# A change to a kernel

A Trainium2 kernel in raw Bass. Each change is traced through the code before it is run; then its result is given, and at the end why.

## The kernel

This version passes the check below. Parts that the changes do not touch are left out, as marked.

~~~python
from contextlib import ExitStack
import numpy as np
import concourse.bass as bass
from concourse import mybir
P = 128
T = 2048
D = 256
TILES = T // P
CH = D // P
S2 = 1601
KT = (S2 + P - 1) // P
LAST = S2 - (KT - 1) * P
H = 16
W = D // H
F = 1024
FT = F // P
BANK = 512
QB = T // BANK
HG = 4
GROUPS = H // HG
EPS = 1e-5
QMAX = 127.0
TINY = 1e-5
ROUND = 12582912.0
# ... lines 25 to 27 left out
C_ROW = MASK_ROW + 3
ROWS = C_ROW + 2
# ... lines 30 to 32 left out
I32 = mybir.dt.int32
# ... lines 34 to 38 left out
class Steps:
    def __init__(self, engine, sem):
        self.engine, self.sem, self.n = engine, sem, 0
# ... lines 42 to 45 left out
    def need(self, n):
        self.engine.wait_ge(self.sem, n)
    def then(self, instruction):
        self.need(self.mark(instruction))
def build(nc, x, ctx_in, mask, wa, wx, bx, w1, w2, cw, cb, cos, sin, out):
    with ExitStack() as whole:
        def sb(stack, name, shape, dt=F32):
            return stack.enter_context(nc.sbuf_tensor(name, shape, dt))
        def ps(stack, name, shape, dt=F32):
            return stack.enter_context(nc.psum_tensor(name, shape, dt))
# ... lines 56 to 61 stand in the diff
        w2q = sb(whole, "w2q", [P, FT, D], BF16)
        wmean = sb(whole, "wmean", [P, 2])
        wmean_inv = sb(whole, "wmean_inv", [P, 2])
        cw_sb = sb(whole, "cw_sb", [P, FT, 3])
        cb_sb = sb(whole, "cb_sb", [P, FT])
        stats = sb(whole, "stats", [P, TILES, 6])
        meanvar = sb(whole, "meanvar", [P, TILES, 2])
# ... lines 69 to 74 stand in the diff
        v_steps = Steps(nc.vector, dve_own)
        p_steps = Steps(nc.gpsimd, pool_own)
        a_steps = Steps(nc.scalar, act_own)
        PER = TILES // QB
        def norm_stats(dve, var_ready, loaded=None):
            for c in range(QB):
                if loaded:
                    dve.wait_ge(loaded[c], 16)
                for t in range(c * PER, (c + 1) * PER):
                    n = v_steps.mark(nc.vector.bn_stats(stats[:, t, :], x_sb[:, t, :]))
                v_steps.need(n)
                for t in range(c * PER, (c + 1) * PER):
                    n = v_steps.mark(nc.vector.bn_aggr(meanvar[:, t, :], stats[:, t, :]))
                v_steps.need(n)
                part = slice(c * PER, (c + 1) * PER)
                nc.vector.tensor_scalar(var_eps[:, part], meanvar[:, part, 1], EPS, None, ALU.add).then_inc(var_ready, 1)
        def norm_root(act, var_ready, std_ready):
            for c in range(QB):
                part = slice(c * PER, (c + 1) * PER)
                act.wait_ge(var_ready, c + 1)
                nc.scalar.activation(std[:, part], var_eps[:, part], ACT.Sqrt).then_inc(std_ready, 1)
        def norm_apply(dve, std_ready, normed, normed_ready):
            for c in range(QB):
                part = slice(c * PER, (c + 1) * PER)
# ... lines 99 to 103 left out
        def transpose_group(pe, src, bank, c, t0):
            for t in range(PER):
                last = nc.tensor.transpose(bank[:, t * P:(t + 1) * P], src[:, t0 + t, c * P:(c + 1) * P], ident[:])
            return last
        with ExitStack() as attn:
# ... lines 109 to 114 left out
            with ExitStack() as st:
                normed = sb(st, "normed1", [P, TILES, D])
                normedT = sb(st, "normedT1", [P, CH, T])
# ... lines 118 to 124 left out
                tp = [ps(st, f"tp1_{i}", [P, BANK]) for i in range(2)]
# ... lines 126 to 128 left out
                x_loaded = [sem(f"x_loaded{c}") for c in range(QB)]
# ... lines 130 to 136 left out
                tp_full = sem("tp1_full")
                tp_copied = sem("tp1_copied")
# ... lines 139 to 147 left out
                def _(sp):
                    for c in range(QB):
                        sp.dma_start(x_sb[:, c * PER:(c + 1) * PER, :],
# ... lines 151 to 156 stand in the diff
                    act.dma_start(w1f[:].rearrange("p (c f) -> p c f", c=CH), w1).then_inc(ffn_loaded, 16)
                    act.dma_start(w2f[:].rearrange("p (c f) -> p c f", c=FT), w2).then_inc(ffn_loaded, 16)
                    act.dma_start(cw_sb[:], cw).then_inc(ffn_loaded, 16)
                    act.dma_start(cb_sb[:], cb).then_inc(ffn_loaded, 16)
                    norm_root(act, var1, std1)
                    def copy_normedT(tb):
                        for c in range(CH):
                            n = tb * CH + c
                            act.wait_ge(tp_full, n + 1)
                            nc.scalar.activation(normedT[:, c, tb * BANK:(tb + 1) * BANK], tp[n % 2][:], ACT.Copy).then_inc(tp_copied, 1)
                    copy_normedT(0)
                    for tb in range(QB):
                        if tb + 1 < QB:
                            copy_normedT(tb + 1)
                        for j in range(2):
                            n = tb * 2 + j
                            act.wait_ge(v_full, n + 1)
                            nc.scalar.activation(v_sb[:, 2 * n:2 * n + 2, :], v_ps[n % 2][:].rearrange("p (t d) -> p t d", t=2),
                                                 ACT.Copy).then_inc(v_copied, 1)
                @block.gpsimd
                def _(pool):
# ... lines 178 to 187 left out
                    for n in range(2 * QB):
                        dst = (qT, kT)[n % 2]
                        cols = slice(n // 2 * BANK, (n // 2 + 1) * BANK)
# ... lines 191 to 253 left out
            with ExitStack() as st:
# ... lines 255 to 271 left out
                x1_done = sem("x1_done")
# ... lines 273 to 335 left out
                def _(act):
                    def exps(i):
                        act.wait_ge(bias_ready, i + 1)
                        if i < 2:
                            act.wait_ge(probs_clear, i + 1)
                        else:
                            act.wait_ge(tp_full, through[i - 2])
                        wide = width(i)
                        nc.scalar.activation(probs[i % 2][:, 0:wide], s_ps[:, 0:wide], ACT.Exp, bias=bias[:, i:i + 1],
                                             scale=SCALE, accum_out=total[:, i:i + 1]).then_inc(probs_ready, 1)
                    exps(0)
                    for i in range(TILES):
                        if i + 1 < TILES:
                            exps(i + 1)
                        for g in own(i, 0):
                            copy_group(act, lambda o, s: nc.scalar.activation(o, s, ACT.Copy), g)
                @block.vector
                def _(dve):
                    def row_max(i):
                        dve.wait_ge(s_full, i + 1)
                        v_steps.then(nc.vector.tensor_reduce(neg_max[:, i:i + 1], s_ps[:, 0:width(i)], AX.X, ALU.max, negate=True))
                        nc.vector.tensor_scalar(bias[:, i:i + 1], neg_max[:, i:i + 1], SCALE, None, ALU.mult).then_inc(bias_ready, 1)
                    def residual(i):
                        dve.wait_ge(probs_ready, i + 1)
                        v_steps.then(nc.vector.reciprocal(total_inv[:, i:i + 1], total[:, i:i + 1]))
# ... lines 361 to 366 stand in the diff
                            row_max(i + 1)
                        if i:
                            residual(i - 1)
                        for g in own(i, 1):
                            copy_group(dve, nc.vector.tensor_copy, g)
                    residual(TILES - 1)
                @block.gpsimd
                def _(pool):
                    for i in range(2):
                        nc.gpsimd.memset(probs[i][:], 0.0).then_inc(probs_clear, 1)
                    for n, (src, dst) in enumerate(((w1f, w1q), (w2f, w2q))):
                        flat = dst[:].rearrange("p a b -> p (a b)")
                        p_steps.then(nc.gpsimd.tensor_scalar(w_round[:], src[:], wmean_inv[:, n:n + 1], 1.0, ALU.mult, ALU.min))
                        p_steps.then(nc.gpsimd.tensor_scalar(w_round[:], w_round[:], -1.0, ROUND, ALU.max, ALU.add))
                        p_steps.then(nc.gpsimd.tensor_scalar(flat, w_round[:], ROUND, None, ALU.subtract))
        with ExitStack() as cross:
            key_feats = sb(cross, "key_feats", [P, H, KT * P], BF16)
# ... lines 384 to 401 stand in the diff
                key_tok = [sb(st, f"key_tok{i}", [P, H, FW], BF16) for i in range(NFK)]
                tp = [ps(st, f"tp3_{i}", [P, BANK]) for i in range(2)]
# ... lines 404 to 412 stand in the diff
                normed2 = sem("normed2_ready")
                tp_full = sem("tp3_full")
                tp_copied = sem("tp3_copied")
                ctx_full = sem("ctx_full")
                q_full = sem("q_full")
                q_ready = sem("q_ready")
# ... lines 419 to 424 left out
                tok_ready = sem("tok_ready")
                kf_full = sem("kf_full")
                kf_copied = sem("kf_copied")
                mask_done = sem("mask_done")
# ... lines 429 to 451 stand in the diff
                            act.wait_ge(kv_read, 2 * s + 1)
                            if s >= NFK:
                                act.wait_ge(kf_full, 2 * (s - NFK + 1))
                            nc.scalar.activation(key_tok[b][0:k, :, 0:W], k_f[0:k, b, :].rearrange("p (h w) -> p h w", h=H),
                                                 ACT.Copy).then_inc(high_ready, 1)
                        if 1 <= s <= KT:
                            k, b = keys_in(s - 1), (s - 1) % NFK
                            act.wait_ge(rest_ready, s)
                            nc.scalar.activation(key_tok[b][0:k, :, W:2 * W], k_rest[0:k, b, :].rearrange("p (h w) -> p h w", h=H),
                                                 ACT.Copy).then_inc(middle_ready, 1)
                        if s >= 2:
                            k, b = keys_in(s - 2), (s - 2) % NFK
                            act.wait_ge(rest2_ready, s - 1)
                            act.wait_ge(middle_ready, s - 1)
                            nc.scalar.activation(key_tok[b][0:k, :, 2 * W:3 * W], k_rest2[0:k, b, :].rearrange("p (h w) -> p h w", h=H),
# ... lines 467 to 480 stand in the diff
                    nc.gpsimd.memset(values_sb[:, :, :, W:W + 1], 1.0)
                    for b in range(NFK):
                        n = p_steps.mark(nc.gpsimd.memset(key_tok[b][:], 0.0))
                    p_steps.need(n)
                    for b in range(NFK):
                        nc.gpsimd.memset(key_tok[b][:, :, C_ROW:ROWS], 1.0).then_inc(mask_done, 1)
                    for s in range(KT + 1):
                        if s < KT:
                            k, b = keys_in(s), s % NFK
                            pool.wait_ge(high_ready, s + 1)
                            nc.gpsimd.tensor_tensor(k_rest[0:k, b, :].rearrange("p (h w) -> p h w", h=H), k_f[0:k, b, :].rearrange("p (h w) -> p h w", h=H),
                                                    key_tok[b][0:k, :, 0:W], ALU.subtract).then_inc(rest_ready, 1)
                        if s:
                            k, b = keys_in(s - 1), (s - 1) % NFK
                            pool.wait_ge(middle_ready, s)
                            nc.gpsimd.tensor_tensor(k_rest2[0:k, b, :].rearrange("p (h w) -> p h w", h=H), k_rest[0:k, b, :].rearrange("p (h w) -> p h w", h=H),
# ... lines 497 to 502 stand in the diff
                    v_steps.then(nc.vector.tensor_tensor(mask_rest[:], mask_f[:], mask_parts[:, :, 0], ALU.subtract))
                    v_steps.then(nc.vector.tensor_copy(mask_parts[:, :, 1], mask_rest[:]))
                    v_steps.then(nc.vector.tensor_tensor(mask_f[:], mask_rest[:], mask_parts[:, :, 1], ALU.subtract))
# ... lines 506 to 511 stand in the diff
                            n = 2 * kt + half
                            dve.wait_ge(kf_full, n + 1)
                            nc.vector.tensor_copy(key_feats[0:ROWS, half * H // 2:(half + 1) * H // 2, kt * P:(kt + 1) * P],
                                                  kf_ps[n % 2][0:ROWS, :, :]).then_inc(kf_copied, 1)
                    for kt in range(KT):
                        k, b = keys_in(kt), kt % NFK
                        dve.wait_ge(kv_full, kt + 1)
                        if kt >= NFK:
                            dve.wait_ge(kf_full, 2 * (kt - NFK + 1))
                        nc.vector.tensor_tensor(k_f[0:k, b, :], kv_ps[kt % 2][0:k, 0:D], bx_sb[0:k, 1, :], ALU.add).then_inc(kv_read, 1)
                        nc.vector.tensor_tensor(values_sb[0:k, kt, :, 0:W], kv_ps[kt % 2][0:k, D:2 * D].rearrange("p (h w) -> p h w", h=H),
                                                bx_sb[0:k, 2, :].rearrange("p (h w) -> p h w", h=H), ALU.add).then_inc(kv_read, 1)
                        nc.vector.tensor_copy(key_tok[b][0:k, :, MASK_ROW:C_ROW],
                                              mask_parts[0:k, kt:kt + 1, :].to_broadcast([k, H, 3])).then_inc(mask_done, 1)
                        if kt >= 3:
# ... lines 527 to 552 stand in the diff
                    for n in range(NCG):
                        a, b = ctx_groups[n // CH]
                        if n >= 2:
                            pe.wait_ge(tp_copied, n - 1)
                        for j in range(a, b):
                            k = keys_in(j)
# ... lines 559 to 566 stand in the diff
                        pe.wait_ge(mask_done, NFK + kt + 1)
                        for half in range(2):
                            n = 2 * kt + half
                            if n >= 2:
                                pe.wait_ge(kf_copied, n - 1)
                            for h in range(H // 2):
                                last = nc.tensor.transpose(kf_ps[n % 2][0:ROWS, h, :], key_tok[b][:, half * H // 2 + h, 0:ROWS], ident_b[:])
                            last.then_inc(kf_full, 1)
                    for kt in range(KT):
# ... lines 576 to 578 left out
                        for c in range(CH):
                            last = nc.tensor.matmul(kv_ps[kt % 2][0:k, :], ctxT[:, c, kt * P:kt * P + k],
                                                    wx_sb[:, c, 1:3, :].rearrange("p a d -> p (a d)"), start=c == 0, stop=c == CH - 1)
                        last.then_inc(kv_full, 1)
                        if kt >= 3:
# ... lines 584 to 605 stand in the diff
QT = BANK // P
ROUNDS = QB * GROUPS
STEPS = KT
CHUNKS = 4
NMAX = QT * HG * CHUNKS
OUT_STEP = 2
# ... lines 612 to 614 left out
LEAD = OUT_STEP + 1
# ... lines 616 to 623 left out
class Step:
    def __init__(self, qb, s):
        self.static = isinstance(qb, int)
        self.n = qb * BLOCK_STEPS + s
        self.k = s % STEPS
        self.round = qb * GROUPS + s // STEPS
# ... lines 630 to 633 left out
    def block(self, ahead):
        return self.qb + (self.over + ahead) // GROUPS
    def event(self, what):
        place = {"out": 0, "feats0": 1, "feats1": 2, "max": 3}[what] + PRO_EVENTS - 1
        missing = 0
        if self.static:
            missing = 2 * max(0, self.round - (ROUNDS - 2)) + max(0, self.round - (ROUNDS - 1))
            if what == "max" and self.round >= ROUNDS - 2:
                missing += 2
        return self.round * 4 + place - missing
# ... lines 644 to 651 left out
def cross_attention(nc, x_sb, key_feats, values_sb, q_all, ident, ident_b, sb, ps, sem, v_steps, p_steps):
    with ExitStack() as st:
# ... lines 654 to 672 left out
        tok_ready = sem("q_tok_ready")
# ... lines 674 to 690 left out
        block = st.enter_context(nc.Block())
        @block.gpsimd
        def _(pool):
            p_steps.then(nc.gpsimd.memset(q_tok[:], 1.0))
# ... lines 695 to 697 left out
            def split(t0, g, count):
                src = q_all[:, bass.ds(t0, QT), g * HG * W:(g + 1) * HG * W].rearrange("p t (h w) -> p t h w", h=HG)
                rest = q_rest[:].rearrange("p t (h w) -> p t h w", h=HG)
                rest2 = q_rest2[:].rearrange("p t (h w) -> p t h w", h=HG)
# ... lines 702 to 708 stand in the diff
                hold(parts_ready, count * 4 + 1)
                nc.gpsimd.tensor_tensor(rest, src, part(0), ALU.subtract).then_inc(parts_ready, 1)
                again(1, 0)
                again(2, 0)
                hold(parts_ready, count * 4 + 2)
                nc.gpsimd.tensor_copy(part(3), rest).then_inc(parts_ready, 1)
                hold(parts_ready, count * 4 + 3)
                nc.gpsimd.tensor_tensor(rest2, rest, part(3), ALU.subtract).then_inc(parts_ready, 1)
                again(4, 3)
                hold(parts_ready, count * 4 + 4)
                nc.gpsimd.tensor_copy(part(5), rest2).then_inc(tok_ready, 1)
# ... lines 720 to 726 left out
        def _(sp):
            def place(g, count):
                sp.wait_ge(max_rows_ready, count + 1)
                for j in range(2):
                    sp.dma_start(q_feats[g][C_ROW + j:C_ROW + j + 1, :, :], max_rows[j * HG:(j + 1) * HG, :]).then_inc(max_placed, 16)
            place(0, 0)
            def step(s):
                if s.k == MAX_STEP and s.has(1):
                    place((s.g + 1) % GROUPS, s.round + 1)
            run_steps(sp, step)
        @block.scalar
        def _(act):
# ... lines 739 to 777 left out
        def _(dve):
            dve.sem_inc(max_read, CREDIT)
            def maxes(js, base):
                for j in js:
                    c = chunk(j % CHUNKS)
                    h, t = j // (CHUNKS * QT), j // CHUNKS % QT
                    dve.wait_ge(max_mm, base + j + 1)
                    nc.vector.tensor_reduce(part_max[:, t * HG + h, j % CHUNKS:j % CHUNKS + 1], m_ps[j % 2][:, 0:c.stop - c.start], AX.X,
                                            ALU.max).then_inc(max_read, 1)
            def finish_max(count):
                dve.wait_ge(max_read, (count + 1) * NMAX + CREDIT)
                nc.vector.tensor_reduce(neg_max[:], part_max[:].rearrange("p (t h) c -> p t h c", t=QT), AX.X, ALU.max, negate=True).then_inc(neg_ready, 1)
# ... lines 790 to 792 left out
                nc.vector.tensor_tensor(neg_rest[:], neg_max[:], max_tok[:, :, 0, :], ALU.subtract).then_inc(neg_ready, 1)
                dve.wait_ge(neg_ready, count * 3 + 3)
                nc.vector.tensor_copy(max_tok[:, :, 1, :], neg_rest[:]).then_inc(max_tok_ready, 1)
            def residual(t0, g, count, event):
                view = misc[:].rearrange("p (t h w) -> p t h w", t=QT, h=HG)
                dve.wait_ge(misc_full, event + 1)
                nc.vector.reciprocal(total_inv[:], view[:, :, :, W]).then_inc(total_ready, 1)
                dve.wait_ge(total_ready, count + 1)
                nc.vector.tensor_tensor(normal[:], view[:, :, :, 0:W], total_inv[:].rearrange("p t (h a) -> p t h a", a=1).to_broadcast([P, QT, HG, W]),
                                        ALU.mult).then_inc(misc_free, 1)
                dve.wait_ge(misc_free, event + 2)
                heads = x_sb[:, bass.ds(t0, QT), g * HG * W:(g + 1) * HG * W]
                nc.vector.tensor_tensor(heads, heads, normal[:].rearrange("p t h w -> p t (h w)"), ALU.add).then_inc(x2_ready, 1)
            maxes(range(NMAX), 0)
            finish_max(0)
# ... lines 808 to 818 stand in the diff
            residual((QB - 1) * QT, GROUPS - 1, ROUNDS - 1, FINAL_EVENT)
        @block.tensor
        def _(pe):
            pe.sem_inc(values_done, CREDIT)
            def feats(g, r, count, event):
                pe.wait_ge(tok_ready, (count + 1) * 4)
                pe.wait_ge(misc_free, event + 1)
                for h in range(2):
                    for t in range(QT):
                        last = nc.tensor.transpose(misc_b[0:C_ROW, (h * QT + t) * P:(h * QT + t + 1) * P], q_tok[:, t, 2 * r + h, 0:C_ROW], ident_b[:])
                last.then_inc(misc_full, 1)
                if r:
                    pe.wait_ge(misc_full, event + 1)
                    pe.sem_inc(tok_used, 1)
            def max_rows_up(count, event):
                pe.wait_ge(max_tok_ready, count + 1)
                pe.wait_ge(misc_free, event + 1)
                for t in range(QT):
                    last = nc.tensor.transpose(misc_b[0:2 * HG, t * P:(t + 1) * P], max_tok[:, t, :, :].rearrange("p j h -> p (j h)"), ident_b[:])
                last.then_inc(misc_full, 1)
            def maxes(js, g, base):
                for j in js:
                    c = chunk(j % CHUNKS)
                    h, t = j // (CHUNKS * QT), j // CHUNKS % QT
                    pe.wait_ge(max_read, base + j + 1)
                    nc.tensor.matmul(m_ps[j % 2][:, 0:c.stop - c.start], q_feats[g][0:C_ROW, h, t * P:(t + 1) * P],
                                     key_feats[0:C_ROW, g * HG + h, c], start=True, stop=True).then_inc(max_mm, 1)
            def outs(count, event):
                pe.wait_ge(out_copied, count + 2)
                pe.wait_ge(misc_free, event + 1)
                for t in range(QT):
                    last = nc.tensor.transpose(misc[:, t * P:(t + 1) * P], outT[:, t * P:(t + 1) * P], ident[:])
# ... lines 851 to 861 left out
            def scores(s, j):
                keys = keys_in(s.k)
                pe.wait_ge(exps_done, s.n * 2 + j + 1)
                for i in range(2):
                    h = 2 * j + i
                    last = nc.tensor.matmul(s_ps[j][0:keys, i, :], key_feats[0:ROWS, s.g * HG + h, s.k * P:s.k * P + keys],
                                            q_feats[s.g][0:ROWS, h, :], start=True, stop=True)
                last.then_inc(scores_ready, 1)
            def values(g, k, n, count):
# ... lines 871 to 874 left out
                for h in range(HG):
                    last = nc.tensor.matmul(o_ps[h * 32:(h + 1) * 32, :], values_sb[0:keys, k, g * HG + h, :],
                                            probs[(2 * (g * STEPS + k) + h // 2) % 4][0:keys, h % 2, :],
                                            start=k == 0, stop=k == STEPS - 1, tile_position=(0, h * 32))
                last.then_inc(values_done, 1)
            def step(s):
                if s.k == 0:
                    pe.wait_ge(max_placed, (s.round + 1) * 32)
                ahead, js = max_work(s.k)
                js = list(js) if s.has(ahead) else []
                if js and s.k == FINISH_STEP + 1:
                    pe.wait_ge(misc_free, s.event("feats1") + 2)
                g, base = (s.g + ahead) % GROUPS, (s.round + ahead) * NMAX
# ... lines 888 to 894 stand in the diff
                    r = s.k - FEATS_STEP
                    feats((s.g + 2) % GROUPS, r, s.round + 2, s.event(f"feats{r}"))
                if s.k == MAX_STEP and s.has(1):
                    max_rows_up(s.round + 1, s.event("max"))
                if s.k:
# ... lines 900 to 906 stand in the diff
FINAL_EVENT = PRO_EVENTS - 1 + 4 * ROUNDS - 5
def feed_forward(nc, x_sb, out, ident, ident_b, w1q, w2q, wmean, cw_sb, cb_sb, meanvar, rstd, std, sb, ps, sem, v_steps,
                 norm_stats, norm_root):
    PER = TILES // QB
    HALF = T // 2
    with ExitStack() as ffn:
        act_out = sb(ffn, "act_out", [P, FT, T])
# ... lines 914 to 927 left out
        def transpose_tiles(bank, src, t0):
            for t in range(PER):
                last = nc.tensor.transpose(bank[:, t * P:(t + 1) * P], src[:, t0 + t, :], ident[:])
            return last
        with ExitStack() as st:
            normed = sb(st, "normed5", [P, TILES, D])
            levels = sb(st, "levels", [P, TILES, D], BF16)
            raw_peak = sb(st, "raw_peak", [P, TILES])
            tp = [ps(st, f"tp5_{i}", [P, BANK]) for i in range(4)]
# ... lines 937 to 939 left out
            levels_ready = sem("levels_ready")
# ... lines 941 to 966 left out
            def _(act):
                norm_root(act, var3, std3)
                for n in range(QB):
                    act.wait_ge(tp_full, n + 1)
                    nc.scalar.activation(scale_bc[:, n * BANK:(n + 1) * BANK], tp[n][:], ACT.Copy).then_inc(tp_copied, 1)
                for n in range(2 * CH):
                    act.wait_ge(tp_full, QB + n + 1)
                    half, c = n // CH, n % CH
                    nc.scalar.activation(levelsT[:, c, half * HALF:(half + 1) * HALF], lt[n][:], ACT.Copy).then_inc(tp_copied, 1)
            @block.tensor
            def _(pe):
                pe.wait_ge(spread_ready, 1)
                for n in range(QB):
                    transpose_tiles(tp[n], spread, n * PER).then_inc(tp_full, 1)
                for n in range(2 * CH):
                    half, c = n // CH, n % CH
                    pe.wait_ge(levels_ready, TILES // 2 * (half + 1))
                    for t in range(TILES // 2):
                        last = nc.tensor.transpose(lt[n][:, t * P:(t + 1) * P], levels[:, half * TILES // 2 + t, c * P:(c + 1) * P], ident_b[:])
                    last.then_inc(tp_full, 1)
# ... lines 987 to 1003 left out
            def _(pe):
                for f in range(FT):
                    if f >= 2:
                        pe.wait_ge(h_copied, f - 1)
                    for tb in range(QB):
                        for c in range(CH):
                            last = nc.tensor.matmul(h_ps[f % 2][:, tb * BANK:(tb + 1) * BANK], w1q[:, c, f * P:(f + 1) * P],
                                                    levelsT[:, c, tb * BANK:(tb + 1) * BANK], start=c == 0, stop=c == CH - 1)
                    last.then_inc(h_full, 1)
# ... lines 1013 to 1039 left out
            def _(pool):
                for i in range(2):
                    nc.gpsimd.memset(hidden[i][:, 0:1], 0.0).then_inc(edges, 1)
                    nc.gpsimd.memset(hidden[i][:, T + 1:T + 2], 0.0).then_inc(edges, 1)
                for f in range(FT):
                    pool.wait_ge(h_copied, f + 1)
                    mid = hidden[f % 2][:, 1:T + 1]
                    nc.gpsimd.tensor_tensor(mid, mid, scale_bc[:], ALU.mult).then_inc(h_scaled, 1)
# ... lines 1048 to 1065 left out
        with ExitStack() as st:
            levels2 = sb(st, "levels2", [P, FT, T], BF16)
# ... lines 1068 to 1082 left out
            def _(pe):
                for n in range(QB):
                    for t in range(PER):
                        cols = slice((n * PER + t) * P, (n * PER + t + 1) * P)
                        last = nc.tensor.transpose(t_ps[:, cols], biggest[:, cols], ident[:])
# ... lines 1088 to 1090 left out
                for n in range(QB):
                    transpose_tiles(t_ps[:, n * BANK:(n + 1) * BANK], spread, n * PER).then_inc(tp_full, 1)
                for n in range(TILES // 2):
                    pe.wait_ge(levels_ready, FT * (n // 4 + 1))
                    if n >= 4:
                        pe.wait_ge(y_read, 2 * (n - 3))
                    for t in range(2):
                        tile = 2 * n + t
                        for f in range(FT):
                            last = nc.tensor.matmul(y_ps[n % 4][:, t * D:(t + 1) * D], levels2[:, f, tile * P:(tile + 1) * P], w2q[:, f, :],
                                                    start=f == 0, stop=f == FT - 1)
                    last.then_inc(y_full, 1)
            @block.scalar
            def _(act):
                for n in range(QB):
                    act.wait_ge(tp_full, n + 2)
                    nc.scalar.activation(scale_bc[:, n * BANK:(n + 1) * BANK], t_ps[:, n * BANK:(n + 1) * BANK], ACT.Copy).then_inc(tp_copied, 1)
                for n in range(2 * FT):
                    part = act_out[:, n % FT, n // FT * HALF:(n // FT + 1) * HALF]
                    act.wait_ge(scaled, n + 1)
                    nc.scalar.activation(part, part, ACT.Copy, bias=ROUND).then_inc(rounded, 1)
            @block.gpsimd
            def _(pool):
# ... lines 1114 to 1120 stand in the diff
                nc.vector.tensor_reduce(raw_peak[:], t_ps[:].rearrange("p (t f) -> p t f", f=P), AX.X, ALU.max).then_inc(peaks_read, 1)
                dve.wait_ge(peaks_read, 1)
                scales(raw_peak[:], 1)
                spread_rows(quant, spread_ready)
                for n in range(2 * FT):
                    cols = slice(n // FT * HALF, (n // FT + 1) * HALF)
                    dve.wait_ge(tp_copied, 2 * (n // FT + 1))
                    nc.vector.tensor_tensor(act_out[:, n % FT, cols], act_out[:, n % FT, cols], scale_bc[:, cols], ALU.mult).then_inc(scaled, 1)
                for tile in range(TILES):
                    dve.wait_ge(y_full, tile // 2 + 1)
                    nc.vector.scalar_tensor_tensor(x_sb[:, tile, :], y_ps[tile // 2 % 4][:, tile % 2 * D:(tile % 2 + 1) * D], dequant[:, tile:tile + 1],
                                                   x_sb[:, tile, :], ALU.mult, ALU.add).then_inc(y_read, 1)
            @block.sync
            def _(sp):
                for c in range(QB):
                    sp.wait_ge(y_read, PER * (c + 1))
                    sp.dma_start(out[c * BANK:(c + 1) * BANK, :].rearrange("(t p) d -> p t d", p=P), x_sb[:, c * PER:(c + 1) * PER, :]).then_inc(stored, 16)
                sp.wait_ge(stored, 16 * QB)
# ... lines 1139 to 1180 left out
~~~

## The check

Each version is built for the chip and then run in the instruction-level simulator with its race detector on. The run must end, and the outputs must be finite and agree with the reference within bounds. A version can fail by a data race, a semaphore race, a deadlock, NaN or inf, wrong values, a read of memory that it has not written, or a refusal by the build. The simulator fills memory that was never written with NaN and refuses most reads of bytes that still belong to an earlier tile.

## Change 1, to the kernel above

~~~diff
--- before.py
+++ after.py
@@ -56,6 +56,10 @@
         def sem(name):
             return whole.enter_context(nc.semaphore(name))
         x_sb = sb(whole, "x_sb", [P, TILES, D])
+        ctx_sb = sb(whole, "ctx_sb", [P, KT, D])
+        wx_sb = sb(whole, "wx_sb", [P, CH, 3, D])
+        bx_sb = sb(whole, "bx_sb", [P, 3, D])
+        mask_i = sb(whole, "mask_i", [P, KT], I32)
         ident = sb(whole, "ident", [P, P])
         ident_b = sb(whole, "ident_b", [P, P], BF16)
         w1q = sb(whole, "w1q", [P, CH, F], BF16)
@@ -69,6 +73,9 @@
         var_eps = sb(whole, "var_eps", [P, TILES])
         std = sb(whole, "std", [P, TILES])
         rstd = sb(whole, "rstd", [P, TILES])
+        mask_loaded = sem("mask_loaded")
+        ctx_loaded = sem("ctx_loaded")
+        wx_loaded = sem("wx_loaded")
         dve_own = sem("dve_own")
         pool_own = sem("pool_own")
         act_own = sem("act_own")
@@ -151,6 +158,11 @@
                                      x[c * BANK:(c + 1) * BANK, :].rearrange("(t p) d -> p t d", p=P)).then_inc(x_loaded[c], 16)
                     sp.dma_start(cos_sb[:], cos).then_inc(table_loaded, 16)
                     sp.dma_start(sin_sb[:], sin).then_inc(table_loaded, 16)
+                    sp.dma_start(ctx_sb[:, 0:KT - 1, :], ctx_in[0:(KT - 1) * P, :].rearrange("(t p) d -> p t d", p=P)).then_inc(ctx_loaded, 16)
+                    sp.dma_start(ctx_sb[0:LAST, KT - 1, :], ctx_in[(KT - 1) * P:S2, :]).then_inc(ctx_loaded, 16)
+                    sp.dma_start(wx_sb[:], wx).then_inc(wx_loaded, 16)
+                    sp.dma_start(bx_sb[:], bx).then_inc(wx_loaded, 16)
+                    sp.dma_start(mask_i[:], mask).then_inc(mask_loaded, 16)
                 @block.scalar
                 def _(act):
                     act.dma_start(wa_sb[:], wa).then_inc(wa_loaded, 16)
@@ -361,6 +373,9 @@
                         dve.wait_ge(pv_done, through[i])
                         nc.vector.scalar_tensor_tensor(x_sb[:, i, :], o_ps[i % 2][:, 0:D], total_inv[:, i:i + 1], x_sb[:, i, :],
                                                        ALU.mult, ALU.add).then_inc(x1_done, 1)
+                        dve.wait_ge(x1_done, i + 1)
+                        v_steps.then(nc.vector.bn_stats(stats[:, i, :], x_sb[:, i, :]))
+                        nc.vector.bn_aggr(meanvar[:, i, :], stats[:, i, :])
                     row_max(0)
                     for i in range(TILES):
                         if i + 1 < TILES:
@@ -384,18 +399,14 @@
             values_sb = sb(cross, "values_sb", [P, KT, H, 2 * W])
             q_all = sb(cross, "q_all", [P, TILES, D])
             with ExitStack() as st:
-                normed = sb(st, "normed2", [P, PER, D])
-                normedT = sb(st, "normedT2", [P, CH, BANK])
-                ctx_sb = sb(st, "ctx_sb", [P, KT, D])
+                normed = [sb(st, f"normed2_{i}", [P, PER, D]) for i in range(2)]
+                normedT = [sb(st, f"normedT2_{i}", [P, CH, BANK]) for i in range(2)]
                 ctxT = sb(st, "ctxT", [P, CH, KT * P])
-                wx_sb = sb(st, "wx_sb", [P, CH, 3, D])
-                bx_sb = sb(st, "bx_sb", [P, 3, D])
                 bq_scaled = sb(st, "bq_scaled", [P, D])
-                mask_i = sb(st, "mask_i", [P, KT], I32)
                 mask_f = sb(st, "mask_f", [P, KT])
                 mask_rest = sb(st, "mask_rest", [P, KT])
                 mask_parts = sb(st, "mask_parts", [P, KT, 3], BF16)
-                NFK = 5
+                NFK = 4
                 k_f = sb(st, "k_f", [P, NFK, D])
                 k_rest = sb(st, "k_rest", [P, NFK, D])
                 k_rest2 = sb(st, "k_rest2", [P, NFK, D])
@@ -404,9 +415,6 @@
                 q_ps = [ps(st, f"q_ps{i}", [P, BANK]) for i in range(2)]
                 kv_ps = [ps(st, f"kv_ps{i}", [P, BANK]) for i in range(2)]
                 kf_ps = [ps(st, f"kf_ps{i}", [P, H // 2, P], BF16) for i in range(2)]
-                mask_loaded = sem("mask_loaded")
-                ctx_loaded = sem("ctx_loaded")
-                wx_loaded = sem("wx_loaded")
                 bq_ready = sem("bq_ready")
                 var2 = sem("var2_ready")
                 std2 = sem("std2_ready")
@@ -429,23 +437,25 @@
                 block = st.enter_context(nc.Block())
                 ctx_groups = [(a, min(a + 4, KT)) for a in range(0, KT, 4)]
                 NCG = len(ctx_groups) * CH
-                @block.sync
-                def _(sp):
-                    sp.dma_start(ctx_sb[:, 0:KT - 1, :], ctx_in[0:(KT - 1) * P, :].rearrange("(t p) d -> p t d", p=P)).then_inc(ctx_loaded, 16)
-                    sp.dma_start(ctx_sb[0:LAST, KT - 1, :], ctx_in[(KT - 1) * P:S2, :]).then_inc(ctx_loaded, 16)
-                    sp.dma_start(mask_i[:], mask).then_inc(mask_loaded, 16)
                 def copy_ctx(n):
                     a, b = ctx_groups[n // CH]
                     cols = slice(a * P, min(b * P, S2))
                     return ctxT[:, n % CH, cols], tp[n % 2][:, 0:cols.stop - cols.start]
                 @block.scalar
                 def _(act):
-                    act.dma_start(wx_sb[:], wx).then_inc(wx_loaded, 16)
-                    act.dma_start(bx_sb[:], bx).then_inc(wx_loaded, 16)
+                    act.wait_ge(var2, 1)
+                    nc.scalar.activation(std[:], var_eps[:], ACT.Sqrt).then_inc(std2, 1)
                     for n in range(NCG):
                         act.wait_ge(tp_full, n + 1)
                         o, s = copy_ctx(n)
                         nc.scalar.activation(o, s, ACT.Copy).then_inc(tp_copied, 1)
+                    for tb in range(QB):
+                        for c in range(CH):
+                            n = NCG + tb * CH + c
+                            act.wait_ge(tp_full, n + 1)
+                            if tb >= 2:
+                                act.wait_ge(q_full, 2 * (tb - 1))
+                            nc.scalar.activation(normedT[tb % 2][:, c, :], tp[n % 2][:], ACT.Copy).then_inc(tp_copied, 1)
                     for s in range(KT + 2):
                         if s < KT:
                             k, b = keys_in(s), s % NFK
@@ -467,14 +477,6 @@
                                                  ACT.Copy).then_inc(tok_ready, 1)
                             nc.scalar.activation(key_tok[b][0:k, :, 3 * W:5 * W], key_tok[b][0:k, :, 0:2 * W], ACT.Copy).then_inc(tok_ready, 1)
                             nc.scalar.activation(key_tok[b][0:k, :, 5 * W:6 * W], key_tok[b][0:k, :, 0:W], ACT.Copy).then_inc(tok_ready, 1)
-                    norm_root(act, var2, std2)
-                    for tb in range(QB):
-                        for c in range(CH):
-                            n = NCG + tb * CH + c
-                            act.wait_ge(tp_full, n + 1)
-                            if tb:
-                                act.wait_ge(q_full, 2 * tb)
-                            nc.scalar.activation(normedT[:, c, :], tp[n % 2][:], ACT.Copy).then_inc(tp_copied, 1)
                 @block.gpsimd
                 def _(pool):
                     p_steps.then(nc.gpsimd.memset(values_sb[:, :, :, W:2 * W], 0.0))
@@ -497,6 +499,7 @@
                                                     key_tok[b][0:k, :, W:2 * W], ALU.subtract).then_inc(rest2_ready, 1)
                 @block.vector
                 def _(dve):
+                    nc.vector.tensor_scalar(var_eps[:], meanvar[:, :, 1], EPS, None, ALU.add).then_inc(var2, 1)
                     dve.wait_ge(mask_loaded, 16)
                     v_steps.then(nc.vector.tensor_scalar(mask_f[:], mask_i[:], 1.0, 10000.0, ALU.subtract, ALU.mult))
                     v_steps.then(nc.vector.tensor_copy(mask_parts[:, :, 0], mask_f[:]))
@@ -506,6 +509,23 @@
                     v_steps.then(nc.vector.tensor_copy(mask_parts[:, :, 2], mask_f[:]))
                     dve.wait_ge(wx_loaded, 32)
                     nc.vector.tensor_scalar(bq_scaled[:], bx_sb[:, 0, :], W ** -0.5, None, ALU.mult).then_inc(bq_ready, 1)
+                    dve.wait_ge(std2, 1)
+                    v_steps.then(nc.vector.reciprocal(rstd[:], std[:]))
+                    dve.wait_ge(bq_ready, 1)
+                    for tb in range(QB + 1):
+                        if tb < QB:
+                            if tb >= 2:
+                                dve.wait_ge(tp_full, NCG + (tb - 1) * CH)
+                            for t in range(PER):
+                                tt = tb * PER + t
+                                nc.vector.tensor_scalar(normed[tb % 2][:, t, :], x_sb[:, tt, :], meanvar[:, tt, 0:1], rstd[:, tt:tt + 1],
+                                                        ALU.subtract, ALU.mult).then_inc(normed2, 1)
+                        for j in range(2 if tb else 0):
+                            n = 2 * (tb - 1) + j
+                            dve.wait_ge(q_full, n + 1)
+                            for t in range(2):
+                                nc.vector.scalar_tensor_tensor(q_all[:, 2 * n + t, :], q_ps[n % 2][:, t * D:(t + 1) * D], W ** -0.5, bq_scaled[:],
+                                                               ALU.mult, ALU.add).then_inc(q_ready, 1)
                     dve.wait_ge(mask_done, NFK)
                     def copy_feats(kt):
                         for half in range(2):
@@ -527,26 +547,6 @@
                             copy_feats(kt - 3)
                     for kt in range(KT - 3, KT):
                         copy_feats(kt)
-                    norm_stats(dve, var2)
-                    for tb in range(QB):
-                        part = slice(tb * PER, (tb + 1) * PER)
-                        dve.wait_ge(std2, tb + 1)
-                        v_steps.then(nc.vector.reciprocal(rstd[:, part], std[:, part]))
-                        if tb:
-                            dve.wait_ge(tp_full, NCG + tb * CH)
-                        for t in range(PER):
-                            tt = tb * PER + t
-                            nc.vector.tensor_scalar(normed[:, t, :], x_sb[:, tt, :], meanvar[:, tt, 0:1], rstd[:, tt:tt + 1],
-                                                    ALU.subtract, ALU.mult).then_inc(normed2, 1)
-                        for j in range(2):
-                            n = 2 * tb + j
-                            if n == 0:
-                                v_steps.need(v_steps.n)
-                                dve.wait_ge(bq_ready, 1)
-                            dve.wait_ge(q_full, n + 1)
-                            for t in range(2):
-                                nc.vector.scalar_tensor_tensor(q_all[:, 2 * n + t, :], q_ps[n % 2][:, t * D:(t + 1) * D], W ** -0.5, bq_scaled[:],
-                                                               ALU.mult, ALU.add).then_inc(q_ready, 1)
                 @block.tensor
                 def _(pe):
                     pe.wait_ge(ctx_loaded, 32)
@@ -559,8 +559,27 @@
                             last = nc.tensor.transpose(tp[n % 2][:, (j - a) * P:(j - a) * P + k], ctx_sb[0:k, j, n % CH * P:(n % CH + 1) * P],
                                                        ident[0:k, 0:k])
                         last.then_inc(tp_full, 1)
-                    pe.wait_ge(tp_copied, NCG)
                     pe.wait_ge(wx_loaded, 32)
+                    def queries_up(tb):
+                        pe.wait_ge(normed2, PER * (tb + 1))
+                        for c in range(CH):
+                            n = NCG + tb * CH + c
+                            pe.wait_ge(tp_copied, n - 1)
+                            transpose_group(pe, normed[tb % 2], tp[n % 2], c, 0).then_inc(tp_full, 1)
+                    queries_up(0)
+                    for tb in range(QB):
+                        if tb + 1 < QB:
+                            queries_up(tb + 1)
+                        pe.wait_ge(tp_copied, NCG + CH * (tb + 1))
+                        for j in range(2):
+                            n = 2 * tb + j
+                            if n >= 2:
+                                pe.wait_ge(q_ready, 2 * (n - 1))
+                            for t in range(2):
+                                for c in range(CH):
+                                    last = nc.tensor.matmul(q_ps[n % 2][:, t * D:(t + 1) * D], normedT[tb % 2][:, c, (2 * j + t) * P:(2 * j + t + 1) * P],
+                                                            wx_sb[:, c, 0, :], start=c == 0, stop=c == CH - 1)
+                            last.then_inc(q_full, 1)
                     def feats(kt):
                         b = kt % NFK
                         pe.wait_ge(tok_ready, 3 * (kt + 1))
@@ -584,22 +603,6 @@
                             feats(kt - 3)
                     for kt in range(KT - 3, KT):
                         feats(kt)
-                    for tb in range(QB):
-                        pe.wait_ge(normed2, PER * (tb + 1))
-                        for c in range(CH):
-                            n = NCG + tb * CH + c
-                            pe.wait_ge(tp_copied, n - 1)
-                            transpose_group(pe, normed, tp[n % 2], c, 0).then_inc(tp_full, 1)
-                        pe.wait_ge(tp_copied, NCG + CH * (tb + 1))
-                        for j in range(2):
-                            n = 2 * tb + j
-                            if n >= 2:
-                                pe.wait_ge(q_ready, 2 * (n - 1))
-                            for t in range(2):
-                                for c in range(CH):
-                                    last = nc.tensor.matmul(q_ps[n % 2][:, t * D:(t + 1) * D], normedT[:, c, (2 * j + t) * P:(2 * j + t + 1) * P],
-                                                            wx_sb[:, c, 0, :], start=c == 0, stop=c == CH - 1)
-                            last.then_inc(q_full, 1)
             cross_attention(nc, x_sb, key_feats, values_sb, q_all, ident, ident_b, sb, ps, sem, v_steps, p_steps)
         feed_forward(nc, x_sb, out, ident, ident_b, w1q, w2q, wmean, cw_sb, cb_sb, meanvar, rstd, std, sb, ps, sem, v_steps,
                      norm_stats, norm_root)
@@ -702,7 +705,7 @@
                 def part(n):
                     return q_tok[:, :, :, n * W:(n + 1) * W]
                 def again(n, m):
-                    nc.gpsimd.tensor_copy(part(n).rearrange("p t h w -> p (t h) w"), part(m).rearrange("p t h w -> p (t h) w")).then_inc(tok_ready, 1)
+                    nc.gpsimd.tensor_scalar(part(n).rearrange("p t h w -> p (t h) w"), part(m).rearrange("p t h w -> p (t h) w"), 1.0, 0.0, ALU.mult, ALU.add).then_inc(tok_ready, 1)
                 if not isinstance(count, int) or count:
                     hold(tok_used, count)
                 nc.gpsimd.tensor_copy(part(0), src).then_inc(parts_ready, 1)
@@ -808,11 +811,11 @@
             for k in range(FINISH_STEP + 1, STEPS):
                 maxes(max_work(k)[1], NMAX)
             def step(s):
-                if s.k == OUT_STEP and not (s.static and s.round == 0):
-                    residual(s.block(-1) * QT, (s.g - 1) % GROUPS, s.round - 1, s.event("out"))
                 ahead, js = max_work(s.k)
                 if s.has(ahead):
                     maxes(js, (s.round + ahead) * NMAX)
+                if s.k == OUT_STEP and not (s.static and s.round == 0):
+                    residual(s.block(-1) * QT, (s.g - 1) % GROUPS, s.round - 1, s.event("out"))
                 if s.k == FINISH_STEP and s.has(1):
                     finish_max(s.round + 1)
             run_steps(dve, step)
@@ -888,7 +891,7 @@
                 scores(s, 0)
                 maxes(js[0:1], g, base)
                 scores(s, 1)
-                maxes(js[1:2], g, base)
+                maxes(js[1:3], g, base)
                 if s.k == OUT_STEP and not (s.static and s.round == 0):
                     outs(s.round - 1, s.event("out"))
                 if s.k in (FEATS_STEP, FEATS_STEP + 1) and s.has(2):
@@ -900,7 +903,7 @@
                     values(s.g, s.k - 1, s.n - 1, s.round)
                 elif not (s.static and s.round == 0):
                     values((s.g - 1) % GROUPS, STEPS - 1, s.n - 1, s.round - 1)
-                maxes(js[2:], g, base)
+                maxes(js[3:], g, base)
             run_steps(pe, step)
             values(GROUPS - 1, STEPS - 1, ROUNDS * STEPS - 1, ROUNDS - 1)
             outs(ROUNDS - 1, FINAL_EVENT)
@@ -1114,7 +1117,7 @@
                 for n in range(2 * FT):
                     cols = slice(n // FT * HALF, (n // FT + 1) * HALF)
                     pool.wait_ge(rounded, n + 1)
-                    nc.gpsimd.tensor_scalar(levels2[:, n % FT, cols], act_out[:, n % FT, cols], ROUND, None, ALU.subtract).then_inc(levels_ready, 1)
+                    nc.gpsimd.tensor_scalar(levels2[:, n % FT, cols], act_out[:, n % FT, cols], 1.0, -ROUND, ALU.mult, ALU.add).then_inc(levels_ready, 1)
             @block.vector
             def _(dve):
                 dve.wait_ge(tp_full, 1)
~~~

### Trace

1. Hunks in order.
- `ctx_sb`, `wx_sb`, `bx_sb`, `mask_i` and three semaphores move to `whole`.
- The sync queue of the first attention block issues their five DMAs.
- `residual` in attention gains a wait on `x1_done`, `bn_stats` and `bn_aggr`.
- In the cross preparation block, `normed` and `normedT` become pairs, and NFK goes from 5 to 4.
- In that block the query work moves ahead of the key work on ACT, DVE and PE; `norm_stats`, `norm_root` and one `tp_copied` wait go.
- `again` and the `levels2` write become multiply-then-add forms.
- In the cross attention loop, DVE runs `maxes` before `residual`, and PE splits `js` at 3 instead of 2.

2. Loads. `ctx_loaded` gets 2×16 and PE waits for 32. `wx_loaded` gets 2×16; PE and DVE each wait for 32. `mask_loaded` gets 16 and DVE waits for 16. The Trainium skill states that only a semaphore's full count means the data has landed, and every wait takes the full sum. Tile 12 of `ctx_sb` is loaded on 65 rows (LAST = 1601 − 1536), and the transposes read `ctx_sb[0:k, ...]`, so no unwritten row is read.

3. Space in the preparation block. KT = 13.
- `whole`: 16384 + 13312 + 6144 + 3072 + 52 + 512 + 256 + 4096 + 4096 + about 850 = about 48780 bytes.
- Cross: 53248 + 26624 + 16384 = 96256.
- Inner: 8192 + 8192 + 13312 + 1024 + about 180 + 12288 = about 43190.
- `key_tok`: 4·16·FW·2, or 16384 if FW is 128 (its line is not printed).
The sum is about 204600 of about 212800. Against the old block only the pairs (+8192) and NFK (−3072 − 32·FW) count, a growth near 1 KiB if FW is 128. The attention, cross attention and feed-forward phases each gain 22580 bytes; their totals cannot be formed from the printed lines.

4. Attention statistics. `scalar_tensor_tensor` writes `x_sb[:, i, :]` and increments `x1_done`; `dve.wait_ge(x1_done, i + 1)` precedes `bn_stats`. `v_steps.then` waits before `bn_aggr` reads `stats[:, i, :]`. For i = 0, 1, 15 the slots are distinct. Does anything order the last `bn_aggr`, which has no increment, with the `var_eps` read in the next block? They sit in different Blocks. The printed code already relies on that boundary: cross buffers reuse attention space. The boundary therefore must order completed writes, and the read is covered.

5. Statistics chain. DVE increments `var2` once; ACT waits for 1, writes all of `std`, and increments `std2` once; DVE waits for 1 and takes the reciprocal under `v_steps.then`. The removed `v_steps.need(v_steps.n)` covered nothing else: the mask steps are all `then`, and `bq_scaled` has `dve.wait_ge(bq_ready, 1)`.

6. Query pipeline, with NCG = 8 and CH = 2.
- PE `queries_up(0)`: `normed2` ≥ 4; n = 8 needs `tp_copied` ≥ 7, so bank 0's last user n = 6 is copied; n = 9 needs 8.
- `queries_up(1)`: `normed2` ≥ 8, which DVE reaches before its first `q_full` wait. Matmuls for tb 0 wait for `tp_copied` 10.
- DVE at tb 2 waits for `tp_full` 10, so transposes 8 and 9 have read `normed[0]`. ACT at tb 2 waits for `q_full` 2, so both matmul groups of tb 0 have read `normedT[0]`.
- PE n = 2 needs `q_ready` 2, given by DVE's two writes for n = 0. `queries_up(2)` needs `normed2` 12, which follows `q_full` 2; PE has already issued that.
- `queries_up(3)` needs 16: DVE gets there after n = 2, 3, which PE issued before it. DVE's fifth trip only drains n = 6, 7.
No cycle appears, and each bank and buffer reuse has its wait.

7. The removed `pe.wait_ge(tp_copied, NCG)` guarded `ctxT` before the key matmuls. The last query trip waits for `NCG + CH * (tb + 1)` = 16, all ACT copies, before any kv matmul. This closes it.

8. Does NFK = 4 deadlock with `feats(kt - 3)`? At kt = 4, DVE waits for `kv_full` 5 and `kf_full` 2. `feats(0)` runs on PE at kt = 3, after kv matmul 3. It needs `tok_ready` 3, from ACT trip s = 2, which needs DVE's tile 2 and Pool's rest2 of tile 0; neither needs a reused slot. At kt = 12, DVE and ACT want `kf_full` 18, that is `feats(8)`, done by PE at kt = 11. `feats(9)` at kt = 12 needs ACT trip 11, which wants only `kf_full` 16. The ring is long enough. The reuse waits also follow all readers, since `kf_full` follows `tok_ready`. `mask_done` starts at 4 and PE waits for `NFK + kt + 1`, consistent with the new value. Tile 12 uses slot 0, whose rows past 65 hold tile 8's finite values.

9. Pool operands. `tensor_scalar` with 1.0, 0.0 over bf16 keeps the values, and multiply by 1.0 then add −12582912 equals the old subtraction exactly. Both are SBUF operands, and Pool already runs two-op `tensor_scalar` in the weight quantizer.

10. Cross attention at s.k = 2. PE now issues `js[0:3]` before `outs`; `js[2]` reuses bank `m_ps[j % 2]` and waits on `max_read`, hence on DVE reading `js[0]`. With the old DVE order `residual` would wait for `outs` first; the new order reads the maxima first. DVE then needs `js[3:]` before `residual`. Does PE between `outs` and `js[3:]` need `residual`? `values` does not. `feats` in the same step would, through `misc_free`; that requires FEATS_STEP = 2, whose line is not printed. The event order is out, then feats0. At a later feats step, DVE has been given all of step 2's maxima by the end of PE's step 2, so `residual` proceeds. `residual`'s own waits, `misc_full`, `total_ready` and `misc_free`, are unchanged.

11. At other steps `js[1:3]` ahead of `feats` needs only DVE's maxima of that step, and DVE's earlier `residual` depends on an `outs` already issued. `finish_max` stays after `maxes`. PSUM in preparation remains 2 + 2 + 2 + 2 banks.

12. No printed line yields a fault. The riskiest new access is ACT's overwrite of `normedT[tb % 2]`, closed by `act.wait_ge(q_full, 2 * (tb - 1))`; the riskiest order is the DVE swap, closed by PE placing `js[0:3]` before `outs`. Residual risk is the unseen FEATS_STEP and SBUF totals of other phases. The forecast is a pass.

Verdict before the run: it passes the check (chance of passing: 82 in 100).

### Result

The version passed the check.

## Why change 1 passed

A near version deadlocked:

~~~text
DeadlockException: Deadlock detected!
simulate(): machine quiescent with 9 timeline(s) still parked — deadlock:
  Core 0: PE waits for DVE, DVE waits for PE.
  The program has branches, so an instruction said to be still to come may never run.
  Core 0: PE is stuck at I-6324 (Matmult, kernel.py:847): max_read (Sem161) is 149 and must be >= 150. DVE I-3925 (TensorReduce, kernel.py:788) adds 1 on each pass of its loop, and DVE is stuck in that loop at I-4183; 423 more instructions would add to it.
[cut]
~~~

From that version to this one:

~~~diff
--- before.py
+++ after.py
@@ -812,9 +812,9 @@
                 maxes(max_work(k)[1], NMAX)
             def step(s):
-                if s.k == OUT_STEP and not (s.static and s.round == 0):
-                    residual(s.block(-1) * QT, (s.g - 1) % GROUPS, s.round - 1, s.event("out"))
                 ahead, js = max_work(s.k)
                 if s.has(ahead):
                     maxes(js, (s.round + ahead) * NMAX)
+                if s.k == OUT_STEP and not (s.static and s.round == 0):
+                    residual(s.block(-1) * QT, (s.g - 1) % GROUPS, s.round - 1, s.event("out"))
                 if s.k == FINISH_STEP and s.has(1):
                     finish_max(s.round + 1)
~~~

The riskiest place is step `OUT_STEP` of `cross_attention`. There PE now issues `maxes(js[1:3], g, base)` before `outs`, where it used to issue only `js[1:2]`. The matmul of `js[2]` waits on `pe.wait_ge(max_read, base + j + 1)`, and `max_read`, past its initial `CREDIT`, rises only when DVE runs its `maxes`. DVE's `residual` in turn waits on `misc_full`, which `outs` raises.

The near version kept `residual` first on DVE. DVE then waited for `outs`, `outs` stood behind `js[2]` on PE, and `js[2]` waited for a DVE reduction standing behind `residual`.

The message shows this: "PE waits for DVE, DVE waits for PE", with PE at a Matmult where `max_read` is 149 and must be >= 150. With NMAX = 64, 150 is base 128 plus 21 plus 1. DVE's I-4183 is likely the stalled start of `residual`; the message does not name its line.

In this version `maxes(js, (s.round + ahead) * NMAX)` precedes `residual`, so DVE frees the bank, PE reaches `outs`, and `residual` follows. The rule comes from the code's waits and from the Trainium skill's PSUM page, which calls VectorE's queue strict FIFO: a wait at its head holds everything behind. The kernel before the change was safe with `residual` first because only `js[0:2]` preceded `outs`.

On a chip. No chip run of this version is shown, and a pass in the simulator leaves that open.

The trace in hindsight. The forecast was right. Step 10 decided it: it placed `js[0:3]` before `outs`, tied `js[2]` to DVE reading `js[0]`, and saw that the new order "reads the maxima first". Step 12 has one clause backwards: it says the DVE swap is "closed by PE placing `js[0:3]` before `outs`", but that placement opens the hazard and the swap closes it, as step 10 says. Step 10 took the bank credit as two although the value of `CREDIT` is not printed, and "`values` does not" rests on waits that are left out. FEATS_STEP is unprinted too, and step 3 guessed FW. The pass settles the space totals of the other phases and, for the simulator, the doubt over FEATS_STEP.

To carry over. When work that needs another engine's credit moves ahead of a producer on one in-order queue, check that the other engine gives that credit before it waits for the producer.
